# Full hand-synchronised DLRM tower: table gathers, three-part bf16 field split, three cross layers with split-float32r matmuls, and the top MLP

A Trainium2 kernel in raw Bass, reviewed for correctness before it was run.

## The reference

~~~python
import numpy as np
import jax
import jax.numpy as jnp
def _softmax(x, axis=-1):
    return jax.nn.softmax(x, axis=axis)
def _gelu(x):
    return jax.nn.gelu(x, approximate=True)
def _silu(x):
    return jax.nn.silu(x)
def _sigmoid(x):
    return jax.nn.sigmoid(x)
def _layernorm(x, axis=-1, eps=1e-05):
    m = jnp.mean(x, axis=axis, keepdims=True)
    v = jnp.var(x, axis=axis, keepdims=True)
    return (x - m) / jnp.sqrt(v + eps)
def _scatter_add(tgt, idx, src, axis=0):
    return tgt.at[idx].add(src)
def _segment_sum(src, seg, n):
    return jax.ops.segment_sum(src, seg, n)
kernel_name = 'mk_dlrm_tower_d1_rec_r8_261d0f'
def setup_inputs(seed: int=0):
    np.random.seed(seed)
    _w = jnp.asarray
    def _rec_inputs():
        import jax
        import jax.numpy as jnp
        _tk = jax.random.key(seed)
        dense_ctx = jax.random.normal(jax.random.fold_in(_tk, 190), (512, 16), jnp.float32)
        ids = jnp.stack([jax.random.randint(jax.random.fold_in(_tk, 200 + f), (512,), 0, v, jnp.int32) for f, v in enumerate([125000, 1250, 125000, 1250, 125000, 1250, 1000, 125000, 1250, 1000, 1000, 1000, 12500, 1250, 1000, 1000, 1250, 1000, 125000, 1250, 1250, 125000, 125000, 125000, 1000, 1250, 12500, 125000, 1250, 1250, 12500, 125000, 1000, 1250, 1000, 1000, 125000, 125000, 1250, 125000])], axis=1)
        tbl_0 = 0.05 * jax.random.normal(jax.random.fold_in(_tk, 500 + 0), (125000, 16), jnp.float32)
        tbl_1 = 0.05 * jax.random.normal(jax.random.fold_in(_tk, 500 + 1), (1250, 16), jnp.float32)
        tbl_2 = 0.05 * jax.random.normal(jax.random.fold_in(_tk, 500 + 2), (125000, 16), jnp.float32)
        tbl_3 = 0.05 * jax.random.normal(jax.random.fold_in(_tk, 500 + 3), (1250, 16), jnp.float32)
        tbl_4 = 0.05 * jax.random.normal(jax.random.fold_in(_tk, 500 + 4), (125000, 16), jnp.float32)
        tbl_5 = 0.05 * jax.random.normal(jax.random.fold_in(_tk, 500 + 5), (1250, 16), jnp.float32)
        tbl_6 = 0.05 * jax.random.normal(jax.random.fold_in(_tk, 500 + 6), (1000, 16), jnp.float32)
        tbl_7 = 0.05 * jax.random.normal(jax.random.fold_in(_tk, 500 + 7), (125000, 16), jnp.float32)
        tbl_8 = 0.05 * jax.random.normal(jax.random.fold_in(_tk, 500 + 8), (1250, 16), jnp.float32)
        tbl_9 = 0.05 * jax.random.normal(jax.random.fold_in(_tk, 500 + 9), (1000, 16), jnp.float32)
        tbl_10 = 0.05 * jax.random.normal(jax.random.fold_in(_tk, 500 + 10), (1000, 16), jnp.float32)
        tbl_11 = 0.05 * jax.random.normal(jax.random.fold_in(_tk, 500 + 11), (1000, 16), jnp.float32)
        tbl_12 = 0.05 * jax.random.normal(jax.random.fold_in(_tk, 500 + 12), (12500, 16), jnp.float32)
        tbl_13 = 0.05 * jax.random.normal(jax.random.fold_in(_tk, 500 + 13), (1250, 16), jnp.float32)
        tbl_14 = 0.05 * jax.random.normal(jax.random.fold_in(_tk, 500 + 14), (1000, 16), jnp.float32)
        tbl_15 = 0.05 * jax.random.normal(jax.random.fold_in(_tk, 500 + 15), (1000, 16), jnp.float32)
        tbl_16 = 0.05 * jax.random.normal(jax.random.fold_in(_tk, 500 + 16), (1250, 16), jnp.float32)
        tbl_17 = 0.05 * jax.random.normal(jax.random.fold_in(_tk, 500 + 17), (1000, 16), jnp.float32)
        tbl_18 = 0.05 * jax.random.normal(jax.random.fold_in(_tk, 500 + 18), (125000, 16), jnp.float32)
        tbl_19 = 0.05 * jax.random.normal(jax.random.fold_in(_tk, 500 + 19), (1250, 16), jnp.float32)
        tbl_20 = 0.05 * jax.random.normal(jax.random.fold_in(_tk, 500 + 20), (1250, 16), jnp.float32)
        tbl_21 = 0.05 * jax.random.normal(jax.random.fold_in(_tk, 500 + 21), (125000, 16), jnp.float32)
        tbl_22 = 0.05 * jax.random.normal(jax.random.fold_in(_tk, 500 + 22), (125000, 16), jnp.float32)
        tbl_23 = 0.05 * jax.random.normal(jax.random.fold_in(_tk, 500 + 23), (125000, 16), jnp.float32)
        tbl_24 = 0.05 * jax.random.normal(jax.random.fold_in(_tk, 500 + 24), (1000, 16), jnp.float32)
        tbl_25 = 0.05 * jax.random.normal(jax.random.fold_in(_tk, 500 + 25), (1250, 16), jnp.float32)
        tbl_26 = 0.05 * jax.random.normal(jax.random.fold_in(_tk, 500 + 26), (12500, 16), jnp.float32)
        tbl_27 = 0.05 * jax.random.normal(jax.random.fold_in(_tk, 500 + 27), (125000, 16), jnp.float32)
        tbl_28 = 0.05 * jax.random.normal(jax.random.fold_in(_tk, 500 + 28), (1250, 16), jnp.float32)
        tbl_29 = 0.05 * jax.random.normal(jax.random.fold_in(_tk, 500 + 29), (1250, 16), jnp.float32)
        tbl_30 = 0.05 * jax.random.normal(jax.random.fold_in(_tk, 500 + 30), (12500, 16), jnp.float32)
        tbl_31 = 0.05 * jax.random.normal(jax.random.fold_in(_tk, 500 + 31), (125000, 16), jnp.float32)
        tbl_32 = 0.05 * jax.random.normal(jax.random.fold_in(_tk, 500 + 32), (1000, 16), jnp.float32)
        tbl_33 = 0.05 * jax.random.normal(jax.random.fold_in(_tk, 500 + 33), (1250, 16), jnp.float32)
        tbl_34 = 0.05 * jax.random.normal(jax.random.fold_in(_tk, 500 + 34), (1000, 16), jnp.float32)
        tbl_35 = 0.05 * jax.random.normal(jax.random.fold_in(_tk, 500 + 35), (1000, 16), jnp.float32)
        tbl_36 = 0.05 * jax.random.normal(jax.random.fold_in(_tk, 500 + 36), (125000, 16), jnp.float32)
        tbl_37 = 0.05 * jax.random.normal(jax.random.fold_in(_tk, 500 + 37), (125000, 16), jnp.float32)
        tbl_38 = 0.05 * jax.random.normal(jax.random.fold_in(_tk, 500 + 38), (1250, 16), jnp.float32)
        tbl_39 = 0.05 * jax.random.normal(jax.random.fold_in(_tk, 500 + 39), (125000, 16), jnp.float32)
        _rk = jax.random.fold_in(_tk, 7)
        W_top1 = 0.05 * jax.random.normal(jax.random.fold_in(_tk, 801), (400, 512), jnp.float32)
        W_top2 = 0.0441942 * jax.random.normal(jax.random.fold_in(_tk, 802), (512, 256), jnp.float32)
        W_top3 = 0.0625 * jax.random.normal(jax.random.fold_in(_tk, 803), (256, 1), jnp.float32)
        b_top1 = jnp.zeros((512,), jnp.float32)
        b_top2 = jnp.zeros((256,), jnp.float32)
        return (dense_ctx, ids, tbl_0, tbl_1, tbl_2, tbl_3, tbl_4, tbl_5, tbl_6, tbl_7, tbl_8, tbl_9, tbl_10, tbl_11, tbl_12, tbl_13, tbl_14, tbl_15, tbl_16, tbl_17, tbl_18, tbl_19, tbl_20, tbl_21, tbl_22, tbl_23, tbl_24, tbl_25, tbl_26, tbl_27, tbl_28, tbl_29, tbl_30, tbl_31, tbl_32, tbl_33, tbl_34, tbl_35, tbl_36, tbl_37, tbl_38, tbl_39, W_top1, b_top1, W_top2, b_top2, W_top3)
    dense_ctx, ids, tbl_0, tbl_1, tbl_2, tbl_3, tbl_4, tbl_5, tbl_6, tbl_7, tbl_8, tbl_9, tbl_10, tbl_11, tbl_12, tbl_13, tbl_14, tbl_15, tbl_16, tbl_17, tbl_18, tbl_19, tbl_20, tbl_21, tbl_22, tbl_23, tbl_24, tbl_25, tbl_26, tbl_27, tbl_28, tbl_29, tbl_30, tbl_31, tbl_32, tbl_33, tbl_34, tbl_35, tbl_36, tbl_37, tbl_38, tbl_39, W_top1, b_top1, W_top2, b_top2, W_top3 = _rec_inputs()
    def _L0_rec_setup():
        import jax, jax.numpy as jnp
        import numpy as np
        B, M, D = (512, 40, 16)
        DIMS = [128, 128, 128]
        key = jax.random.key(seed)
        k_x, k0, k1, k2 = jax.random.split(key, 4)
        scale = lambda fan_in: (2.0 / fan_in) ** 0.5
        x0 = jax.random.normal(k_x, (B, M, D), dtype=jnp.float32)
        kern0 = jax.random.normal(k0, (DIMS[0], M, M), dtype=jnp.float32) * scale(M * M)
        kern1 = jax.random.normal(k1, (DIMS[1], DIMS[0], M), dtype=jnp.float32) * scale(DIMS[0] * M)
        kern2 = jax.random.normal(k2, (DIMS[2], DIMS[1], M), dtype=jnp.float32) * scale(DIMS[1] * M)
        return {'x0': x0, 'k0': kern0, 'k1': kern1, 'k2': kern2}
    _L0_rec_all = _L0_rec_setup()
    _L0_rec_in = {k: v for k, v in _L0_rec_all.items() if k in ('k0', 'k1', 'k2')}
    del _L0_rec_all
    return {'dense_ctx': dense_ctx, 'ids': ids, 'tbl_0': tbl_0, 'tbl_1': tbl_1, 'tbl_2': tbl_2, 'tbl_3': tbl_3, 'tbl_4': tbl_4, 'tbl_5': tbl_5, 'tbl_6': tbl_6, 'tbl_7': tbl_7, 'tbl_8': tbl_8, 'tbl_9': tbl_9, 'tbl_10': tbl_10, 'tbl_11': tbl_11, 'tbl_12': tbl_12, 'tbl_13': tbl_13, 'tbl_14': tbl_14, 'tbl_15': tbl_15, 'tbl_16': tbl_16, 'tbl_17': tbl_17, 'tbl_18': tbl_18, 'tbl_19': tbl_19, 'tbl_20': tbl_20, 'tbl_21': tbl_21, 'tbl_22': tbl_22, 'tbl_23': tbl_23, 'tbl_24': tbl_24, 'tbl_25': tbl_25, 'tbl_26': tbl_26, 'tbl_27': tbl_27, 'tbl_28': tbl_28, 'tbl_29': tbl_29, 'tbl_30': tbl_30, 'tbl_31': tbl_31, 'tbl_32': tbl_32, 'tbl_33': tbl_33, 'tbl_34': tbl_34, 'tbl_35': tbl_35, 'tbl_36': tbl_36, 'tbl_37': tbl_37, 'tbl_38': tbl_38, 'tbl_39': tbl_39, 'W_top1': W_top1, 'b_top1': b_top1, 'W_top2': W_top2, 'b_top2': b_top2, 'W_top3': W_top3, 'L0_rec_k0': _L0_rec_in['k0'], 'L0_rec_k1': _L0_rec_in['k1'], 'L0_rec_k2': _L0_rec_in['k2']}
def reference(dense_ctx, ids, tbl_0, tbl_1, tbl_2, tbl_3, tbl_4, tbl_5, tbl_6, tbl_7, tbl_8, tbl_9, tbl_10, tbl_11, tbl_12, tbl_13, tbl_14, tbl_15, tbl_16, tbl_17, tbl_18, tbl_19, tbl_20, tbl_21, tbl_22, tbl_23, tbl_24, tbl_25, tbl_26, tbl_27, tbl_28, tbl_29, tbl_30, tbl_31, tbl_32, tbl_33, tbl_34, tbl_35, tbl_36, tbl_37, tbl_38, tbl_39, W_top1, b_top1, W_top2, b_top2, W_top3, L0_rec_k0, L0_rec_k1, L0_rec_k2):
    import jax
    import jax.numpy as jnp
    def _L0_rec_ref(x0, k0, k1, k2):
        import jax, jax.numpy as jnp
        import numpy as np
        B, M, D = (512, 40, 16)
        DIMS = [128, 128, 128]
        x = x0
        outputs = []
        for k in (k0, k1, k2):
            x = jnp.einsum('bhd,bmd,ohm->bod', x, x0, k)
            outputs.append(jnp.sum(x, axis=-1))
        return jnp.concatenate(outputs, axis=1)
    e = jnp.stack([tbl_0[ids[:, 0]], tbl_1[ids[:, 1]], tbl_2[ids[:, 2]], tbl_3[ids[:, 3]], tbl_4[ids[:, 4]], tbl_5[ids[:, 5]], tbl_6[ids[:, 6]], tbl_7[ids[:, 7]], tbl_8[ids[:, 8]], tbl_9[ids[:, 9]], tbl_10[ids[:, 10]], tbl_11[ids[:, 11]], tbl_12[ids[:, 12]], tbl_13[ids[:, 13]], tbl_14[ids[:, 14]], tbl_15[ids[:, 15]], tbl_16[ids[:, 16]], tbl_17[ids[:, 17]], tbl_18[ids[:, 18]], tbl_19[ids[:, 19]], tbl_20[ids[:, 20]], tbl_21[ids[:, 21]], tbl_22[ids[:, 22]], tbl_23[ids[:, 23]], tbl_24[ids[:, 24]], tbl_25[ids[:, 25]], tbl_26[ids[:, 26]], tbl_27[ids[:, 27]], tbl_28[ids[:, 28]], tbl_29[ids[:, 29]], tbl_30[ids[:, 30]], tbl_31[ids[:, 31]], tbl_32[ids[:, 32]], tbl_33[ids[:, 33]], tbl_34[ids[:, 34]], tbl_35[ids[:, 35]], tbl_36[ids[:, 36]], tbl_37[ids[:, 37]], tbl_38[ids[:, 38]], tbl_39[ids[:, 39]]], axis=1)
    z = _L0_rec_ref(e, L0_rec_k0, L0_rec_k1, L0_rec_k2)
    z = z.reshape(z.shape[0], -1)
    h = jnp.concatenate([z, dense_ctx], axis=1)
    h = jnp.maximum(h @ W_top1 + b_top1, 0.0)
    h = jnp.maximum(h @ W_top2 + b_top2, 0.0)
    y = h @ W_top3
    return y
_drawn_inputs = setup_inputs
def setup_inputs(seed=0):
    import zlib
    import numpy as np
    out = dict(_drawn_inputs(seed))
    spreads = {'b_top1': (0.0, 0.528), 'b_top2': (0.0, 0.1)}
    factors = {'tbl_0': 7.591,
     'tbl_1': 6.686,
     'tbl_2': 6.364,
     'tbl_3': 6.631,
     'tbl_4': 6.862,
     'tbl_5': 7.075,
     'tbl_6': 7.29,
     'tbl_7': 7.436,
     'tbl_8': 6.744,
     'tbl_9': 7.481,
     'tbl_10': 7.136,
     'tbl_11': 6.693,
     'tbl_12': 6.404,
     'tbl_13': 6.931,
     'tbl_14': 6.94,
     'tbl_15': 7.043,
     'tbl_16': 6.983,
     'tbl_17': 6.378,
     'tbl_18': 7.213,
     'tbl_19': 6.766,
     'tbl_20': 7.567,
     'tbl_21': 7.93,
     'tbl_22': 7.634,
     'tbl_23': 6.729,
     'tbl_24': 7.581,
     'tbl_25': 6.688,
     'tbl_26': 6.925,
     'tbl_27': 6.852,
     'tbl_28': 6.322,
     'tbl_29': 7.125,
     'tbl_30': 7.16,
     'tbl_31': 6.972,
     'tbl_32': 6.914,
     'tbl_33': 6.189,
     'tbl_34': 7.025,
     'tbl_35': 6.541,
     'tbl_36': 6.805,
     'tbl_37': 6.144,
     'tbl_38': 6.807,
     'tbl_39': 6.667,
     'L0_rec_k1': 8.0,
     'L0_rec_k2': 8.0}
    for name, (base, spread) in spreads.items():
        noise = np.random.default_rng([zlib.crc32(name.encode()), seed]).standard_normal(out[name].shape)
        drawn = base * np.exp(spread * noise) if base else spread * noise
        out[name] = jnp.asarray(drawn.astype(out[name].dtype))
    for name, factor in factors.items():
        out[name] = (out[name] * factor).astype(out[name].dtype)
    return out
~~~

## The kernel

A first version; none has passed the check yet.

The kernel computes the whole tower in four tiles of 128 rows, with every engine synchronised by explicit semaphores. Fields are gathered, split into three bf16 parts and transposed, so that 0/1 selection matmuls can rotate or broadcast them almost exactly. Layer 1 uses the symmetry of the products over 21 shifts. Layer 2 splits products and weights into float32r high and low parts, sharing the low parts between Pool and Vector and sending one block in eight through as plain float32. Layer 3 contracts over the embedding axis first, because only its sum is needed, and an fp32 MLP finishes.

~~~python
from contextlib import ExitStack
import concourse.bass as bass
from concourse import mybir
F32 = mybir.dt.float32
F32R = mybir.dt.float32r
BF16 = mybir.dt.bfloat16
I32 = mybir.dt.int32
ALU = mybir.AluOpType
ACT = mybir.ActivationFunctionType
AX = mybir.AxisListType
B = 512
M = 40
D = 16
H = 128
DENSE = 16
N1, N2 = 512, 256
P = 128
TILES = B // P
CH = 512
CHUNKS = D * P // CH
DQ = D // 4
PARTS = 3
XK = PARTS * M
SHIFTS = M // 2 + 1
S_IN = P // M
K1B = SHIFTS // S_IN
PAIRS = (K1B + 1) // 2
R = 4
HG = H // 32
MJ = M // R
UNITS = MJ
HALVES = 2 * UNITS * CHUNKS
RING = 4
LAG = 5
RAW_LAG = 2
VB = 4
LOW = (("P", "P", "P", "D"), ("P", "P", "D", "R"))
GB = 8
GROUPS = P // GB
def pool_cols(v):
    return LOW[v // 2 % 2][2 * (v % 2):2 * (v % 2) + 2].count("P")
def pool_ops(v):
    return sum(pool_cols(x) > 0 for x in range(v + 1))
def block_kind(v, i):
    return LOW[v // 2 % 2][2 * (v % 2) + i]
def dve_ops(v):
    return sum(block_kind(x, i) == "D" for x in range(v + 1) for i in range(2))
def has_raw(v):
    return any(block_kind(v, i) == "R" for i in range(2))
def raw_ops(v):
    return sum(has_raw(x) for x in range(v + 1))
RAWJ = [j for j in range(MJ) if "R" in LOW[j % 2]]
RAWG = LOW[1].index("R")
def build(nc, t_):
    ctx = ExitStack()
    with ctx:
        def sb(name, shape, dt=F32):
            return ctx.enter_context(nc.sbuf_tensor(name, shape, dt))
        def sem(name):
            return ctx.enter_context(nc.semaphore(name))
        ids_now = sb("ids_now", [P, M], I32)
        emb = sb("emb", [P, M * D])
        rest = sb("rest", [P, D, M])
        parts = sb("parts", [P, D, XK], BF16)
        x0s = sb("x0s", [XK, CHUNKS * CH], BF16)
        xh = sb("xh", [P, CHUNKS * CH])
        u = sb("u", [P, CHUNKS, HG, CH])
        u_flat = u[:, :, :, :].rearrange("p q g n -> p (q g n)")
        prod = sb("prod", [P, RING, 2 * CH])
        prod_hi = sb("prod_hi", [P, RING, 2 * CH], F32R)
        prod_lo = sb("prod_lo", [P, RING, 2 * CH], F32R)
        k1h = sb("k1h", [P, MJ, HG, H], F32R)
        k1l = sb("k1l", [P, MJ, HG, H], F32R)
        k1raw = sb("k1raw", [P, len(RAWJ), H])
        k2w = sb("k2w", [P, M, H])
        k0w = sb("k0w", [S_IN * M, K1B, H])
        sel = sb("sel", [XK, MJ * P], BF16)
        rot = sb("rot", [XK, (K1B + 1) * S_IN * M], BF16)
        pick = sb("pick", [XK, M], BF16)
        ident = sb("ident", [P, P])
        ident_b = sb("ident_b", [P, P], BF16)
        mask = sb("mask", [P, GB])
        diag = sb("diag", [P, 2, GB, M])
        x2t = sb("x2t", [P, 2, P])
        z = [sb(f"z{i}", [P, B]) for i in range(3)]
        dense = sb("dense", [DENSE, B])
        w1 = sb("w1", [P, 3, N1])
        w1d = sb("w1d", [DENSE, N1])
        w2 = sb("w2", [P, N1 // P, N2])
        w3 = sb("w3", [P, N2 // P])
        b1 = sb("b1", [P, N1 // P])
        b2 = sb("b2", [P, N2 // P])
        y = sb("y", [1, B])
        k1_raw_all = u_flat[:, 0:MJ * HG * H]
        k0_turned = u_flat[0:S_IN * M, MJ * HG * H:MJ * HG * H + K1B * H]
        consts = prod[:, :, :].rearrange("p r n -> p (r n)")
        u1 = prod[0:S_IN * M, 2:4, :].rearrange("p r n -> p (r n)")
        gsb = u_flat[:, 0:M * P].rearrange("p (m b) -> p m b", m=M)
        mlp = prod[:, :, :].rearrange("p r n -> p (r n)")
        h1 = mlp[:, 0:4 * B].rearrange("p (k b) -> p k b", k=4)
        h2 = mlp[:, 4 * B:6 * B].rearrange("p (k b) -> p k b", k=2)
        SEL_N, ROT_N = MJ * P, (K1B + 1) * S_IN * M
        ps = ctx.enter_context(nc.psum_tensor("ps", [P, 8, CH], F32))
        ACC, VBANK, XBANK = 0, 2, 6
        ps_b = [ps[0:XK, XBANK + i, :].bitcast(BF16) for i in range(2)]
        s_ids = sem("s_ids")
        s_const = sem("s_const")
        s_k1 = sem("s_k1")
        s_k0 = sem("s_k0")
        s_tail = sem("s_tail")
        s_gather = sem("s_gather")
        s_copies = [sem(f"s_copies{q}") for q in range(CHUNKS)]
        s_out = sem("s_out")
        s_sel = sem("s_sel")
        s_k1h = sem("s_k1h")
        s_k1l = sem("s_k1l")
        s_k0w = sem("s_k0w")
        s_part0 = sem("s_part0")
        s_rest = sem("s_rest")
        s_part1 = sem("s_part1")
        s_parts = sem("s_parts")
        s_turned = sem("s_turned")
        s_x0s = sem("s_x0s")
        s_u1_ps = sem("s_u1_ps")
        s_u1 = sem("s_u1")
        s_v1 = sem("s_v1")
        s_p1 = sem("s_p1")
        s_mm1 = sem("s_mm1")
        s_x1 = sem("s_x1")
        s_z1 = sem("s_z1")
        s_v2 = sem("s_v2")
        s_p2 = sem("s_p2")
        s_hi = sem("s_hi")
        s_lo_pool = sem("s_lo_pool")
        s_lo_dve = sem("s_lo_dve")
        s_raw = sem("s_raw")
        s_mm2 = sem("s_mm2")
        s_x2 = sem("s_x2")
        s_z2 = sem("s_z2")
        s_x2t_ps = sem("s_x2t_ps")
        s_x2t = sem("s_x2t")
        s_x0t_ps = sem("s_x0t_ps")
        s_diag = sem("s_diag")
        s_g_ps = sem("s_g_ps")
        s_g = sem("s_g")
        s_z3_ps = sem("s_z3_ps")
        s_z3 = sem("s_z3")
        s_h1_ps = sem("s_h1_ps")
        s_h1 = sem("s_h1")
        s_h2_ps = sem("s_h2_ps")
        s_h2 = sem("s_h2")
        s_y_ps = sem("s_y_ps")
        s_y = sem("s_y")
        passed = sem("passed")
        def wait_alone(eng, s, value):
            eng.wait_ge(s, value)
            eng.sem_inc(passed, 1)
        block = ctx.enter_context(nc.Block())
        @block.sync
        def _(sp):
            ids_h = t_["ids"]
            sp.dma_start(ids_now[:, :], ids_h[0:P, :]).then_inc(s_ids, 16)
            sp.dma_start(consts[0:XK, 0:SEL_N + ROT_N + M], t_["consts"]).then_inc(s_const, 16)
            sp.dma_start(ident[:, :], t_["ident"]).then_inc(s_const, 16)
            sp.dma_start(k0w[:, :, :], t_["k0_straight"]).then_inc(s_k0, 16)
            sp.dma_start(k0_turned, t_["k0_turned"]).then_inc(s_k0, 16)
            sp.dma_start(k1_raw_all, t_["k1"]).then_inc(s_k1, 16)
            sp.dma_start(k1raw[:, :, :],
                         t_["k1"].rearrange("p (j g o) -> p j g o", j=MJ, g=HG)[:, RAWJ[0]::2, RAWG, :]
                         ).then_inc(s_tail, 16)
            sp.dma_start(mask[:, :], t_["mask"]).then_inc(s_tail, 16)
            sp.dma_start(k2w[:, :, :], t_["k2"]).then_inc(s_tail, 16)
            sp.dma_start(w1[:, :, :], t_["W_top1"][0:3 * P, :].rearrange("(k p) n -> p k n", p=P)
                         ).then_inc(s_tail, 16)
            sp.dma_start(w1d[:, :], t_["W_top1"][3 * P:3 * P + DENSE, :]).then_inc(s_tail, 16)
            sp.dma_start(w2[:, :, :], t_["W_top2"].rearrange("(k p) n -> p k n", p=P)).then_inc(s_tail, 16)
            sp.dma_start(w3[:, :], t_["w3"]).then_inc(s_tail, 16)
            sp.dma_start(b1[:, :], t_["b1"]).then_inc(s_tail, 16)
            sp.dma_start(b2[:, :], t_["b2"]).then_inc(s_tail, 16)
            sp.dma_start(dense[:, :], t_["dense"]).then_inc(s_tail, 16)
            def replicate(t, q):
                sp.wait_ge(s_x1, t * CHUNKS + q + 1)
                for g in range(HG):
                    for r in range(R):
                        sp.dma_start(u[32 * r:32 * r + 32, q, g, :],
                                     xh[32 * g:32 * g + 32, q * CH:(q + 1) * CH]).then_inc(s_copies[q], 16)
            sp.wait_ge(s_k1l, 5)
            sp.wait_ge(s_k0w, 1)
            sp.wait_ge(s_gather, M * 16)
            sp.dma_start(ids_now[:, :], ids_h[P:2 * P, :]).then_inc(s_ids, 16)
            for q in range(CHUNKS):
                replicate(0, q)
            with sp.Fori(1, TILES - 1) as t:
                sp.wait_ge(s_gather, t * (M * 16) + M * 16)
                sp.dma_start(ids_now[:, :], ids_h[bass.ds(t * P + P, P), :]).then_inc(s_ids, 16)
                sp.wait_ge(s_z3_ps, t)
                for q in range(CHUNKS):
                    replicate(t, q)
            sp.wait_ge(s_z3_ps, TILES - 1)
            for q in range(CHUNKS):
                replicate(TILES - 1, q)
            sp.wait_ge(s_y, 1)
            sp.dma_start(t_["out"], y[:, :]).then_inc(s_out, 16)
            sp.wait_ge(s_out, 16)
        @block.gpsimd
        def _(pool):
            def gather(t):
                wait_alone(pool, s_ids, (t + 1) * 16)
                for m in range(M):
                    nc.gpsimd.indirect_dma_start(
                        emb[:, m * D:(m + 1) * D], None, t_[f"tbl_{m}"],
                        bass.IndirectOffsetOnAxis(ap=ids_now[:, m:m + 1], axis=0)).then_inc(s_gather, 16)
            def low_parts(t):
                for v in range(HALVES):
                    n = pool_cols(v) * CH
                    if not n:
                        continue
                    pool.wait_ge(s_hi, t * HALVES + v + 1)
                    if v >= RING:
                        wait_alone(pool, s_mm2, t * HALVES + v - RING + 1)
                    nc.gpsimd.tensor_tensor(prod_lo[:, v % RING, 0:n], prod[:, v % RING, 0:n],
                                            prod_hi[:, v % RING, 0:n].bitcast(F32),
                                            ALU.subtract).then_inc(s_lo_pool, 1)
            gather(0)
            with pool.Fori(0, TILES - 1) as t:
                wait_alone(pool, s_rest, t + 1)
                gather(t + 1)
                low_parts(t)
            low_parts(TILES - 1)
        @block.scalar
        def _(act):
            act.wait_ge(s_const, 32)
            nc.scalar.copy(ident_b[:, :], ident[:, :])
            nc.scalar.copy(sel[:, :], consts[0:XK, 0:SEL_N])
            nc.scalar.copy(rot[:, :], consts[0:XK, SEL_N:SEL_N + ROT_N])
            nc.scalar.copy(pick[:, :], consts[0:XK, SEL_N + ROT_N:SEL_N + ROT_N + M]).then_inc(s_sel, 1)
            act.wait_ge(s_k1, 16)
            k1h_f = k1h[:, :, :, :].rearrange("p j g o -> p (j g o)")
            for i in range(5):
                n = MJ * HG * H // 5
                nc.scalar.copy(k1h_f[:, i * n:(i + 1) * n], k1_raw_all[:, i * n:(i + 1) * n]).then_inc(s_k1h, 1)
            with act.Fori(0, TILES) as t:
                emb_dm = emb[:, :].rearrange("p (m d) -> p d m", m=M)
                act.wait_ge(s_gather, (t + 1) * (M * 16))
                nc.scalar.copy(parts[:, :, 0:M], emb_dm).then_inc(s_part0, 1)
                act.wait_ge(s_rest, t + 1)
                nc.scalar.copy(parts[:, :, M:2 * M], rest[:, :, :]).then_inc(s_part1, 1)
                x0_db = x0s[:, :].rearrange("p (b d) -> p d b", d=D)
                for i in range(D // DQ):
                    act.wait_ge(s_turned, t * (D // DQ) + i + 1)
                    nc.scalar.copy(x0_db[:, i * DQ:(i + 1) * DQ, :],
                                   ps_b[i % 2][:, 0:DQ * P].rearrange("p (d b) -> p d b", d=DQ)).then_inc(s_x0s, 1)
                for q in range(CHUNKS):
                    act.wait_ge(s_u1_ps, t * CHUNKS + q + 1)
                    nc.scalar.copy(u1[:, q * CH:(q + 1) * CH], ps[0:S_IN * M, XBANK + q % 2, :]).then_inc(s_u1, 1)
                for q in range(CHUNKS):
                    act.wait_ge(s_mm1, t * (CHUNKS * PAIRS) + (q + 1) * PAIRS)
                    nc.scalar.copy(xh[:, q * CH:(q + 1) * CH], ps[:, ACC + q % 2, :]).then_inc(s_x1, 1)
                for v in range(HALVES + LAG + 1):
                    if v < HALVES:
                        n = CH * sum(block_kind(v, i) != "R" for i in range(2))
                        act.wait_ge(s_p2, t * HALVES + v + 1)
                        if v >= RING:
                            wait_alone(act, s_mm2, t * HALVES + v - RING + 1)
                        nc.scalar.copy(prod_hi[:, v % RING, 0:n], prod[:, v % RING, 0:n]).then_inc(s_hi, 1)
                    q = (v - LAG) // (2 * UNITS)
                    if q >= 1 and (v - LAG) % (2 * UNITS) == 0:
                        if q == 1:
                            wait_alone(act, s_z1, t + 1)
                        act.wait_ge(s_mm2, t * HALVES + 2 * UNITS * q)
                        nc.scalar.copy(xh[:, (q - 1) * CH:q * CH], ps[:, ACC + (q - 1) % 2, :]).then_inc(s_x2, 1)
                for n in range(GROUPS + 1):
                    if n < GROUPS:
                        act.wait_ge(s_x2t_ps, t * GROUPS + n + 1)
                        if n >= 2:
                            wait_alone(act, s_g_ps, t * GROUPS + n - 1)
                        nc.scalar.copy(x2t[:, n % 2, :], ps[:, XBANK + n % 2, 0:P]).then_inc(s_x2t, 1)
                    if n >= 1:
                        k = n - 1
                        act.wait_ge(s_g_ps, t * GROUPS + k + 1)
                        nc.scalar.copy(gsb[:, :, k * GB:(k + 1) * GB].rearrange("p m b -> p b m"),
                                       ps[:, VBANK + k % 2, 0:GB * M].rearrange("p (b m) -> p b m", b=GB)
                                       ).then_inc(s_g, 1)
                wait_alone(act, s_z3_ps, t + 1)
                nc.scalar.copy(z[2][:, bass.ds(t * P, P)], ps[:, ACC, 0:P]).then_inc(s_z3, 1)
            act.wait_ge(s_tail, 10 * 16)
            for i in range(N1 // P):
                act.wait_ge(s_h1_ps, i + 1)
                nc.scalar.activation(h1[:, i, :], ps[:, VBANK + i, :], ACT.Relu, bias=b1[:, i:i + 1]).then_inc(s_h1, 1)
            for i in range(N2 // P):
                act.wait_ge(s_h2_ps, i + 1)
                nc.scalar.activation(h2[:, i, :], ps[:, XBANK + i, :], ACT.Relu, bias=b2[:, i:i + 1]).then_inc(s_h2, 1)
            act.wait_ge(s_y_ps, 1)
            nc.scalar.copy(y[:, :], ps[0:1, ACC, :]).then_inc(s_y, 1)
        @block.vector
        def _(dve):
            dve.wait_ge(s_k0, 32)
            nc.vector.tensor_tensor(k0w[:, :, :].rearrange("p k o -> p (k o)"),
                                    k0w[:, :, :].rearrange("p k o -> p (k o)"), k0_turned,
                                    ALU.add).then_inc(s_k0w, 1)
            k1h_f = k1h[:, :, :, :].rearrange("p j g o -> p (j g o)")
            k1l_f = k1l[:, :, :, :].rearrange("p j g o -> p (j g o)")
            for i in range(5):
                n = MJ * HG * H // 5
                dve.wait_ge(s_k1h, i + 1)
                nc.vector.tensor_tensor(k1l_f[:, i * n:(i + 1) * n], k1_raw_all[:, i * n:(i + 1) * n],
                                        k1h_f[:, i * n:(i + 1) * n].bitcast(F32), ALU.subtract).then_inc(s_k1l, 1)
            with dve.Fori(0, TILES) as t:
                emb_dm = emb[:, :].rearrange("p (m d) -> p d m", m=M)
                dve.wait_ge(s_part0, t + 1)
                nc.vector.tensor_tensor(rest[:, :, :], emb_dm, parts[:, :, 0:M], ALU.subtract).then_inc(s_rest, 1)
                dve.wait_ge(s_part1, t + 1)
                nc.vector.tensor_tensor(parts[:, :, 2 * M:3 * M], rest[:, :, :], parts[:, :, M:2 * M],
                                        ALU.subtract).then_inc(s_parts, 1)
                for i in range(CHUNKS * PAIRS):
                    q, k = divmod(i, PAIRS)
                    n = min(2, K1B - 2 * k)
                    dve.wait_ge(s_v1, t * (CHUNKS * PAIRS) + i + 1)
                    if k == 0:
                        wait_alone(dve, s_u1, t * CHUNKS + q + 1)
                    if i >= 2:
                        wait_alone(dve, s_mm1, t * (CHUNKS * PAIRS) + i - 1)
                    nc.vector.tensor_tensor(
                        prod[0:S_IN * M, i % 2, :].rearrange("p (a n) -> p a n", a=2)[:, 0:n, :],
                        u1[:, q * CH:(q + 1) * CH].unsqueeze(1).to_broadcast([S_IN * M, n, CH]),
                        ps[0:S_IN * M, VBANK + 2 * (i % 2):VBANK + 2 * (i % 2) + n, :],
                        ALU.mult).then_inc(s_p1, 1)
                wait_alone(dve, s_x1, t * CHUNKS + CHUNKS)
                nc.vector.tensor_reduce(z[0][:, bass.ds(t * P, P)],
                                        xh[:, :].rearrange("p (b d) -> p b d", d=D), AX.X, ALU.add).then_inc(s_z1, 1)
                for v in range(HALVES + 2):
                    if v < HALVES:
                        c, w = divmod(v, 2 * UNITS)
                        unit = v // 2
                        if w == 0:
                            wait_alone(dve, s_copies[c], (t + 1) * (16 * HG * R))
                        if v % 2 == 0:
                            wait_alone(dve, s_v2, t * (UNITS * CHUNKS) + unit + 1)
                        if v < RING:
                            if v < 2:
                                wait_alone(dve, s_mm1, (t + 1) * (CHUNKS * PAIRS) + v - 1)
                        else:
                            wait_alone(dve, s_hi, t * HALVES + v - RING + 1)
                            if pool_cols(v - RING):
                                wait_alone(dve, s_lo_pool, t * pool_ops(HALVES - 1) + pool_ops(v - RING))
                            if dve_ops(v - RING) > (dve_ops(v - RING - 1) if v > RING else 0):
                                wait_alone(dve, s_lo_dve, t * dve_ops(HALVES - 1) + dve_ops(v - RING))
                            if has_raw(v - RING):
                                wait_alone(dve, s_raw, t * raw_ops(HALVES - 1) + raw_ops(v - RING))
                        g0 = 2 * (v % 2)
                        nc.vector.tensor_tensor(
                            prod[:, v % RING, :].rearrange("p (g n) -> p g n", g=2),
                            u[:, c, g0:g0 + 2, :],
                            ps[:, VBANK + unit % VB, :].unsqueeze(1).to_broadcast([P, 2, CH]),
                            ALU.mult).then_inc(s_p2, 1)
                    w = v - 2
                    if w >= 0:
                        for i in range(2):
                            if block_kind(w, i) == "D":
                                dve.wait_ge(s_hi, t * HALVES + w + 1)
                                if w >= RING:
                                    wait_alone(dve, s_mm2, t * HALVES + w - RING + 1)
                                cols = slice(i * CH, (i + 1) * CH)
                                nc.vector.tensor_tensor(prod_lo[:, w % RING, cols], prod[:, w % RING, cols],
                                                        prod_hi[:, w % RING, cols].bitcast(F32),
                                                        ALU.subtract).then_inc(s_lo_dve, 1)
                if True:
                    dve.wait_ge(s_tail, 10 * 16)
                for n in range(GROUPS):
                    dve.wait_ge(s_x0t_ps, t * GROUPS + n + 1)
                    if n >= 2:
                        wait_alone(dve, s_g_ps, t * GROUPS + n - 1)
                    nc.vector.tensor_tensor(diag[:, n % 2, :, :],
                                            ps[:, VBANK + 2 + n % 2, 0:M].unsqueeze(1).to_broadcast([P, GB, M]),
                                            mask[:, :].unsqueeze(2).to_broadcast([P, GB, M]),
                                            ALU.mult).then_inc(s_diag, 1)
                wait_alone(dve, s_x2, t * CHUNKS + CHUNKS)
                nc.vector.tensor_reduce(z[1][:, bass.ds(t * P, P)],
                                        xh[:, :].rearrange("p (b d) -> p b d", d=D), AX.X, ALU.add).then_inc(s_z2, 1)
        @block.tensor
        def _(pe):
            pe.wait_ge(s_sel, 1)
            pe.wait_ge(s_k0w, 1)
            with pe.Fori(0, TILES) as t:
                for i in range(D // DQ):
                    if i == 0:
                        pe.wait_ge(s_parts, t + 1)
                    if i >= 2:
                        pe.wait_ge(s_x0s, t * (D // DQ) + i - 1)
                    for d in range(DQ):
                        last = nc.tensor.transpose(ps_b[i % 2][:, d * P:(d + 1) * P], parts[:, i * DQ + d, :],
                                                   ident_b[:, :])
                    last.then_inc(s_turned, 1)
                def three_copies(q):
                    if q == 0:
                        pe.wait_ge(s_x0s, (t + 1) * (D // DQ))
                    if q >= 2:
                        pe.wait_ge(s_u1, t * CHUNKS + q - 1)
                    nc.tensor.matmul(ps[0:S_IN * M, XBANK + q % 2, :], rot[:, K1B * S_IN * M:], x0s[:, q * CH:(q + 1) * CH],
                                     start=True, stop=True).then_inc(s_u1_ps, 1)
                def rotated(i):
                    q, k = divmod(i, PAIRS)
                    if i == 0:
                        pe.wait_ge(s_z3, t)
                    if i >= 2:
                        pe.wait_ge(s_p1, t * (CHUNKS * PAIRS) + i - 1)
                    for a in range(min(2, K1B - 2 * k)):
                        kb = 2 * k + a
                        last = nc.tensor.matmul(ps[0:S_IN * M, VBANK + 2 * (i % 2) + a, :],
                                                rot[:, kb * S_IN * M:(kb + 1) * S_IN * M],
                                                x0s[:, q * CH:(q + 1) * CH], start=True, stop=True)
                    last.then_inc(s_v1, 1)
                def layer1(i):
                    q, k = divmod(i, PAIRS)
                    if k == 0 and q >= 2:
                        pe.wait_ge(s_x1, t * CHUNKS + q - 1)
                    pe.wait_ge(s_p1, t * (CHUNKS * PAIRS) + i + 1)
                    for a in range(min(2, K1B - 2 * k)):
                        kb = 2 * k + a
                        last = nc.tensor.matmul(ps[:, ACC + q % 2, :], k0w[:, kb, :],
                                                prod[0:S_IN * M, i % 2, a * CH:(a + 1) * CH],
                                                start=(kb == 0), stop=(kb == K1B - 1))
                    last.then_inc(s_mm1, 1)
                for i in range(CHUNKS * PAIRS + 1):
                    if i < CHUNKS:
                        three_copies(i)
                    if i < CHUNKS * PAIRS:
                        rotated(i)
                    if i >= 1:
                        layer1(i - 1)
                def broadcast(unit):
                    if unit == 0:
                        pe.wait_ge(s_p1, (t + 1) * (CHUNKS * PAIRS))
                    if unit >= VB:
                        pe.wait_ge(s_p2, t * HALVES + 2 * (unit - VB) + 2)
                    q, j = divmod(unit, UNITS)
                    nc.tensor.matmul(ps[:, VBANK + unit % VB, :], sel[:, j * P:(j + 1) * P],
                                     x0s[:, q * CH:(q + 1) * CH], start=True, stop=True).then_inc(s_v2, 1)
                def layer2_raw(v):
                    q, w = divmod(v, 2 * UNITS)
                    pe.wait_ge(s_p2, t * HALVES + v + 1)
                    for i in range(2):
                        if block_kind(v, i) == "R":
                            nc.tensor.matmul(ps[:, ACC + q % 2, :], k1raw[:, RAWJ.index(w // 2), :],
                                             prod[:, v % RING, i * CH:(i + 1) * CH],
                                             start=False, stop=False).then_inc(s_raw, 1)
                def layer2(v):
                    q, w = divmod(v, 2 * UNITS)
                    j, g0 = w // 2, 2 * (w % 2)
                    if w == 0:
                        if q < 2:
                            pe.wait_ge(s_x1, t * CHUNKS + q + 3)
                        else:
                            pe.wait_ge(s_x2, t * CHUNKS + q - 1)
                    pe.wait_ge(s_hi, t * HALVES + v + 1)
                    if pool_cols(v):
                        pe.wait_ge(s_lo_pool, t * pool_ops(HALVES - 1) + pool_ops(v))
                    if any(block_kind(v, i) == "D" for i in range(2)):
                        pe.wait_ge(s_lo_dve, t * dve_ops(HALVES - 1) + dve_ops(v))
                    for i in range(2):
                        if block_kind(v, i) == "R":
                            continue
                        cols = slice(i * CH, (i + 1) * CH)
                        for n, (w_, x_) in enumerate(((k1h, prod_hi), (k1h, prod_lo), (k1l, prod_hi))):
                            final = w == 2 * UNITS - 1 and n == 2 and all(
                                block_kind(v, x) == "R" for x in range(i + 1, 2))
                            last = nc.tensor.matmul(ps[:, ACC + q % 2, :], w_[:, j, g0 + i, :], x_[:, v % RING, cols],
                                                    start=(w == 0 and i == 0 and n == 0), stop=final)
                    last.then_inc(s_mm2, 1)
                if True:
                    pe.wait_ge(s_k1l, 5)
                    pe.wait_ge(s_tail, 10 * 16)
                broadcast(0)
                for v in range(HALVES + LAG):
                    unit = v // 2 + 1
                    if v % 2 == 0 and unit < UNITS * CHUNKS:
                        broadcast(unit)
                    if v >= LAG:
                        layer2(v - LAG)
                    if 0 <= v - RAW_LAG < HALVES and has_raw(v - RAW_LAG):
                        layer2_raw(v - RAW_LAG)
                for n in range(GROUPS + 1):
                    if n < GROUPS:
                        cols = slice(n * GB * D, (n + 1) * GB * D)
                        if n == 0:
                            pe.wait_ge(s_x2, t * CHUNKS + CHUNKS)
                        if n >= 2:
                            pe.wait_ge(s_x2t, t * GROUPS + n - 1)
                            pe.wait_ge(s_diag, t * GROUPS + n - 1)
                        nc.tensor.transpose(ps[:, XBANK + n % 2, 0:P], xh[:, cols],
                                            ident[:, :]).then_inc(s_x2t_ps, 1)
                        nc.tensor.matmul(ps[:, VBANK + 2 + n % 2, 0:M], x0s[:, cols], pick[:, :],
                                         start=True, stop=True).then_inc(s_x0t_ps, 1)
                    if n >= 1:
                        k = n - 1
                        pe.wait_ge(s_x2t, t * GROUPS + k + 1)
                        pe.wait_ge(s_diag, t * GROUPS + k + 1)
                        if k >= 2:
                            pe.wait_ge(s_g, t * GROUPS + k - 1)
                        nc.tensor.matmul(ps[:, VBANK + k % 2, 0:GB * M], x2t[:, k % 2, :],
                                         diag[:, k % 2, :, :].rearrange("p b m -> p (b m)"),
                                         start=True, stop=True).then_inc(s_g_ps, 1)
                pe.wait_ge(s_g, t * GROUPS + GROUPS)
                for m in range(M):
                    last = nc.tensor.matmul(ps[:, ACC, 0:P], k2w[:, m, :], gsb[:, m, :],
                                            start=(m == 0), stop=(m == M - 1))
                last.then_inc(s_z3_ps, 1)
            pe.wait_ge(s_z3, TILES)
            pe.wait_ge(s_z1, TILES)
            pe.wait_ge(s_z2, TILES)
            for i in range(N1 // P):
                for k in range(3):
                    nc.tensor.matmul(ps[:, VBANK + i, :], w1[:, k, i * P:(i + 1) * P], z[k][:, :],
                                     start=(k == 0), stop=False)
                nc.tensor.matmul(ps[:, VBANK + i, :], w1d[:, i * P:(i + 1) * P], dense[:, :],
                                 start=False, stop=True).then_inc(s_h1_ps, 1)
            for i in range(N2 // P):
                for k in range(N1 // P):
                    pe.wait_ge(s_h1, k + 1)
                    last = nc.tensor.matmul(ps[:, XBANK + i, :], w2[:, k, i * P:(i + 1) * P], h1[:, k, :],
                                            start=(k == 0), stop=(k == N1 // P - 1))
                last.then_inc(s_h2_ps, 1)
            for k in range(N2 // P):
                pe.wait_ge(s_h2, k + 1)
                last = nc.tensor.matmul(ps[0:1, ACC, :], w3[:, k:k + 1], h2[:, k, :],
                                        start=(k == 0), stop=(k == N2 // P - 1))
            last.then_inc(s_y_ps, 1)
def lay_out(inputs):
    import numpy as np
    a = {f"tbl_{m}": inputs[f"tbl_{m}"] for m in range(M)}
    a["ids"] = inputs["ids"]
    a["dense"] = inputs["dense_ctx"].T
    k0 = inputs["L0_rec_k0"].transpose(1, 2, 0)
    straight = np.zeros((S_IN * M, K1B, H), k0.dtype)
    turned = np.zeros((S_IN * M, K1B, H), k0.dtype)
    fields = np.arange(M)
    for s in range(SHIFTS):
        k, i = divmod(s, S_IN)
        other = (fields + s) % M
        straight[i * M:(i + 1) * M, k] = k0[fields, other]
        if 0 < s < M // 2:
            turned[i * M:(i + 1) * M, k] = k0[other, fields]
    a["k0_straight"] = straight
    a["k0_turned"] = turned.reshape(S_IN * M, K1B * H)
    k1 = inputs["L0_rec_k1"].reshape(H, HG, 32, MJ, R)
    a["k1"] = k1.transpose(4, 2, 3, 1, 0).reshape(P, MJ * HG * H)
    a["k2"] = inputs["L0_rec_k2"].transpose(1, 2, 0)
    a["W_top1"] = inputs["W_top1"]
    a["W_top2"] = inputs["W_top2"]
    a["w3"] = inputs["W_top3"].reshape(N2 // P, P).T
    a["b1"] = inputs["b_top1"].reshape(N1 // P, P).T
    a["b2"] = inputs["b_top2"].reshape(N2 // P, P).T
    m_of = np.arange(XK) % M
    sel = (m_of[:, None] == (np.arange(MJ)[:, None] * R + np.arange(P)[None, :] // 32).reshape(-1)[None, :])
    rows = np.arange(S_IN * M)
    shift = [(rows % M + k * S_IN + rows // M) % M for k in range(K1B)] + [rows % M]
    rot = m_of[:, None] == np.concatenate(shift)[None, :]
    pick = m_of[:, None] == fields[None, :]
    a["consts"] = np.concatenate([sel, rot, pick], axis=1).astype(np.float32)
    a["ident"] = np.eye(P, dtype=np.float32)
    a["mask"] = (np.arange(P)[:, None] // D == np.arange(GB)[None, :]).astype(np.float32)
    return {k: np.ascontiguousarray(v) for k, v in a.items()}
def kernel(**inputs):
    import numpy as np
    import concourse.bacc as bacc
    from concourse.bass_utils import run_bass_kernel_spmd
    nc = bacc.Bacc("TRN2", target_bir_lowering=False, num_devices=1)
    laid = lay_out({k: np.asarray(v) for k, v in inputs.items()})
    tensors = {k: nc.dram_tensor(f"in_{k}", v.shape, mybir.dt.from_np(v.dtype), kind="ExternalInput").ap()
               for k, v in laid.items()}
    out = nc.dram_tensor("out_y", (B, 1), F32, kind="ExternalOutput").ap()
    tensors["out"] = out.rearrange("b o -> o b")
    build(nc, tensors)
    r = run_bass_kernel_spmd(nc, [{f"in_{k}": v for k, v in laid.items()}], core_ids=[0])
    return r.results[0]["out_y"]
~~~

## The check

The check is the build for the chip, then a run in the instruction-level simulator with its race detector on. The run must end, and the outputs must be finite and agree with the reference within bounds. The ways it can end:

A. it passes
B. a data race: two accesses to the same memory (SBUF, PSUM or DRAM) that nothing orders, a PSUM bank conflict among them
C. a semaphore race: a wait that different increments can meet, or an increment or clear that is not ordered with a wait and can change what the wait sees
D. deadlock or hang: instructions wait on each other for ever, whether the build finds the cycle, the simulator stops, or the run times out
E. NaN or inf turns up in an output or on the way
F. wrong values: finite, but they differ from the reference by more than the check allows
G. a read of memory that was never written or still holds another tile's data, or an access out of bounds
H. the build refuses the kernel: no space, an operand or instruction that the hardware rules do not allow, or a check of the builder such as low-precision accumulation
I. the chip stops the program with an error

## The review, before the run

**Space.** The SBUF tensors sum to about 202,400 bytes per partition, under the roughly 208 KiB usable. `ps` takes all eight PSUM banks. `consts` needs 2280 of the 4096 columns of `prod`. `k1_raw_all` and `k0_turned` end at column 6016 of the 8192 in `u`.

**Aliases.**
- `u` holds raw weights first. Replication waits for `sp.wait_ge(s_k1l, 5)` and `s_k0w`. Later tiles wait for `s_z3_ps`, after the last `gsb` read.
- `u1` lies in `prod` slots 2 and 3. Vector waits for `s_mm1` up to `(t + 1) * 16` at `v == 1`, before it writes those slots.
- In the next tile `u1` is written after `s_u1_ps`. By then TensorE has waited for the last `s_hi`, `s_lo_pool` and `s_lo_dve`, and has issued its last raw matmul.
- `xh` turns from x1 to x2 after `s_z1`. The `s_p2` wait carries `s_copies` for that chunk.

**Layer 2 ring.** Per tile there are 80 `s_p2`, `s_hi` and `s_mm2`, 60 `s_lo_pool`, 40 `s_lo_dve` and 20 `s_raw`. The helper functions give those same totals.
- `prod[v % 4]` is rewritten only after each reader of `v-4`: ACT, Pool, Vector and the raw matmul.
- `prod_hi` and `prod_lo` wait for `s_mm2` of `v-4`. In the first four halves the order for `prod_lo` comes through `s_hi`, and for `prod_hi` through ACT's own wait for `s_mm2`.
- Progress: the high part of `v` needs layer2(`v-4`), in TensorE trip `v+1`. Reaching that layer2 needs products only up to `v-2`, whose own waits reach back to `v-6`. The low part of `v-4` follows product `v-2`. There is no cycle.
- Raw(`v-4`) is issued in TensorE trip `v-2`, before product `v` needs it.

**Accumulation groups.** Raw(20q+3) and layer2(20q) share trip 20q+5, with layer2 first, so `start=True` comes before any raw add. Raw(20q+19) runs at trip 20q+21, before the final matmul at 20q+24. The next chunk uses the other ACC bank.

**PSUM banks.**
- Banks 2–5: rotated waits for `s_p1` of `i-2`, and broadcast for both halves of `unit-4`. The group phase uses `s_g` and `s_diag`.
- Banks 6–7: `s_x0s`, `s_u1` and `s_x2t` cover each reuse.
- Banks 0–1: `s_x1`, `s_x2` and `s_z3` come before each new start. In layer 2, `q + 3` is right for chunks 0 and 1.

**DMA counts.** `s_tail` has ten DMAs against 160. `s_copies[q]` gets 16 DMAs, 256 per tile. `s_gather` is always waited on at full multiples of 640, and the next gather needs ids loaded after that wait. `passed` is never waited on.

**Tile boundaries.** Pool issues gather `t+1` before its low parts. SP loads those ids before it waits on layer 3. ACT takes `q = 4` at `v = 85`, inside `range(86)`.

**Values.** The shift weights count each pair once: shift 0 is the diagonal, and shift 20 visits both orders without `turned`. `k1` is laid out with partition r·32+a, which matches `sel` and the replication. RAWG 3 and odd `j` match `k1raw`. Three bf16 parts hold about 24 bits, and the dropped low×low term is negligible.

**Uninitialised reads.** The unwritten half of `prod_hi` slot 3 is never read. Layer 1 uses only 120 partitions.

**Operands.** No Vector instruction has two PSUM inputs, and Pool touches only SBUF. Every float32r operand is written as float32r by its producer.

**Least trust.** The reduce into `z[1]` reads `xh`, and ACT overwrites `xh` in the next tile without waiting for `s_z2`. The order runs through Vector program order: the later `s_p1`, then TensorE, then `s_mm1`. VectorE is a strict FIFO (the Trainium skill, "TensorE: Matmul & The Clock Gate"), so a later increment should cover the earlier read. The single `s_sel` after four ACT copies relies on the same property. The second doubt is whether the builder accepts float32r results from Pool.

Chances: A 0.62, B 0.10, C 0.03, D 0.05, E 0.01, F 0.06, G 0.02, H 0.10, I 0.01.

Forecast: A

## The result

The version passed the check.

## Why

The check reported no fault, so every order below held in that run. No earlier try or reduced run is shown, so the reasons come from the code, and the slips named are not run.

**Product ring.** Before Vector rewrites `prod[:, v % RING, :]` it waits for each reader of half `v-4`. The counts follow the `LOW` table: in four consecutive halves there are three Pool operations, two Vector low parts and one raw matmul. That gives 60, 40 and 20 per tile, the same totals that `pool_ops`, `dve_ops` and `raw_ops` return for half 79. Counting one Pool operation per half would soon ask for low parts whose products were not yet issued, and the engines would stop.

The raw wait is a necessary one: `wait_alone(dve, s_raw, t * raw_ops(HALVES - 1) + raw_ops(v - RING))`. For `v % 4 == 3`, the latest broadcast Vector has waited for is issued in TensorE trip `v-3`, and the raw matmul of `v-4` in trip `v-2`. No other wait covers that read.

**Raw matmuls inside an accumulation group.** `layer2_raw` uses `start=False`. The first raw half of chunk q is 20q+3, issued in trip 20q+5. `layer2(20q)` falls in the same trip, since `LAG` is 5, and its `if` stands first. With `LAG` at 6 and the rest unchanged, the raw matmul would be issued a trip before `start=True`, and on a chip its term would be lost. At the other end, raw(20q+19) is issued in trip 20q+21, ahead of layer2(20q+19) in trip 20q+24, so `s_mm2` at 20(q+1) covers it.

**Replication.** Each chunk has its own `s_copies[q]`. A tile adds 16 DMAs of 16, and Vector waits for the full `(t + 1) * (16 * HG * R)`. One DMA fewer in that product would allow reads of `u` before the last copy landed. ACT writes x2 over a chunk of x1 in `xh` only after `s_mm2` for that chunk, which follows the products that waited for its copies.

**`xh` across tiles.** ACT never waits for `s_z2`. The reduce into `z[1]` precedes the next tile's layer 1 products on Vector. Their `s_p1` lets `layer1` run, and `s_mm1` lets ACT write. The order therefore uses Vector's program order. The race detector accepted it.

**Aliases of `prod` and `u`.** ACT writes `u1` in the next tile after it has itself waited for `s_mm2` at 80 in the loop ending at `v = 85`. Vector's first ring writes wait for `s_mm1`, whose last increment follows the last `s_p1`, so every read of `u1` is over. `gsb` is written after ACT has waited for all 80 `s_p2`, and read before `s_z3_ps`.

**Progress.** ACT's copy of `v` needs layer2(`v-4`) in TensorE trip `v+1`. Reaching it needs products only up to `v-2`.

**Values.** Selection rows repeat every 40, so each selection matmul adds all three bf16 parts of a field. The low part is `prod` less the written `prod_hi`, and of the four products of parts only low×low is left out.

**Not settled.** Several waits repeat an order that another chain already gives: Vector's `s_hi` wait is implied by the low-part waits, and SP's `s_z3_ps` wait by `s_x1`. The pass does not show which waits are needed. It also gives no error figure, so the margin to the bounds is unknown.

## On a chip

The pass does not show how the chip rounds `F32R` copies and matmuls, nor how far the result then lies from the bounds; nothing shown states either. Timing on a chip is also open, but the orders traced here rest on semaphores and on program order within an engine, as the code shows.

## The review in hindsight

The forecast was right. What decided it was counting the ring with real totals ("60 `s_lo_pool`, 40 `s_lo_dve` and 20 `s_raw`") and placing raw(20q+3) and layer2(20q) in the same trip with "layer2 first". Those are two places where a plausible slip would give a hang or, on a chip, a lost term.

Naming the `z[1]` reduce as the place of least trust was sound: ACT reuses `xh` there without waiting for `s_z2`, and the chain the review gave is the one in the code. Its other doubt, float32r results from Pool, was settled by the build.

One gap is small. For `consts`, which shares `prod`, the review counted columns and noted that one `s_sel` follows four copies, but did not trace the first overwrites. They are safe: ACT writes `u1` after waiting for `s_u1_ps`, and Vector's first product needs `s_v1`, both from TensorE, which began with `pe.wait_ge(s_sel, 1)`.

## What to carry to other kernels

When operations are shared unevenly between engines, derive the increments and the waits from one table and check that the per-tile totals agree. When some matmuls of a group run ahead of the others, count out the trips to see that the one with `start=True` is issued first, because it clears the accumulation state of its bank (the Trainium skill, "PSUM — Partial Sum Buffer"). Where a reuse has no direct wait, write out the chain of semaphores and program order that replaces it; program order alone does not make it safe for VectorE to read what its own previous instruction wrote (the Trainium skill, "VectorE: DVE Perf Modes"). Wait for DMAs that are in flight together on one semaphore only at their full total.
